# A change to a kernel

A Trainium2 kernel in raw Bass. Each change is traced through the code before it is run; then its result is given, and at the end why.

## The inputs

The reference program's inputs, by name, type and shape:

~~~text
L0_attn_x: float32 [2, 1024, 512]
L0_attn_log_decay: float32 [16]
L0_attn_Wq: float32 [512, 512]
L0_attn_Wk: float32 [512, 512]
L0_attn_Wv: float32 [512, 512]
L0_attn_Wo: float32 [512, 512]
L0_attn_Wg1: float32 [512, 32]
L0_attn_Wg2: float32 [32, 512]
L0_attn_norm_w: float32 [512]
L0_ffn_W1: float32 [2048, 512]
L0_ffn_W2: float32 [512, 2048]
L0_ffn_W3: float32 [2048, 512]
L1_attn_z: float32 [4, 512, 512]
L1_attn_W_bc: float32 [128, 512]
L1_attn_W_dt: float32 [512, 64]
L1_attn_b_dt: float32 [512]
L1_attn_A_log: float32 [512, 32]
L1_attn_D_param: float32 [512]
L1_ffn_w_gate_up: float32 [4096, 512]
L1_ffn_w_down: float32 [512, 2048]
~~~

## The kernel

This version passes the check below. Parts that the changes do not touch are left out, as marked.

~~~python
from contextlib import ExitStack
import concourse.bass as bass
from concourse import mybir
F32 = mybir.dt.float32
F32R = mybir.dt.float32r
BF16 = mybir.dt.bfloat16
I32 = mybir.dt.int32
ALU = mybir.AluOpType
ACT = mybir.ActivationFunctionType
P = 128
D = 512
KD = D // P
BATCH, SEQ = 2, 1024
TOK = BATCH * SEQ
TT = 512
# ... lines 16 to 18 left out
NH, HD = 16, 32
# ... lines 20 to 22 left out
NS = 32
# ... lines 24 to 36 left out
SLOTS = 3
# ... lines 38 to 40 left out
    def sb(self, name, shape, dt=F32):
        return self.ctx.enter_context(self.nc.sbuf_tensor(name, shape, dt))
    def ps(self, name, shape, dt=F32):
        return self.ctx.enter_context(self.nc.psum_tensor(name, shape, dt))
    def sem(self, name):
        return self.nc.alloc_semaphore(name)
# ... lines 47 to 52 left out
def attention_phase(nc, x, en, cn, w13b, w13x, x_dram, aw_d, ld_tok, ld_feat, ld_cols, wg1_d, wg2_d, nw_d, w2n, w2h):
    with ExitStack() as ctx:
        p = Prog(nc, ctx)
        const = p.sb("const", [P, CW])
        pre = p.sb("w_presplit_hi_lo", [P, SLOTS, 2, TT])
        early = pre[:, SLOTS - 1].rearrange("p a t -> p (a t)")
# ... lines 59 to 61 left out
        small = p.sb("attn_small", [P, NH + KD + KD + 1])
        ldt, ldf, nw = small[:, 0:NH], small[:, NH:NH + KD], small[:, NH + KD:NH + 2 * KD]
# ... lines 64 to 82 left out
        og, on = sig, sq
# ... lines 84 to 91 left out
        s_sm, s_early, s_const, s_aw = p.sem("attn_small_in"), p.sem("const_early_in"), p.sem("const_in"), [p.sem(f"attn_w{i}_in") for i in range(4)]
# ... lines 93 to 101 left out
        s_sc, s_pr = p.sem("scores_done"), p.sem("probs_ready")
# ... lines 103 to 105 left out
        s_bl, s_bs = ([p.sem(f"attn_presplit_{n}{b}") for b in range(SLOTS)] for n in ("in", "stored"))
        s_bh, s_bo = p.sem("attn_presplit_hi"), p.sem("attn_presplit_lo")
# ... lines 108 to 127 left out
        def by_dve(items):
            return sum(n in ("kT", "wo", "mb") for n in items)
        def taken(g):
            n = by_dve(ITEMS[:g + 1])
            return (s_dt, n) if by_dve(ITEMS[g:g + 1]) else (s_at, g + 1 - n)
# ... lines 133 to 155 left out
        with nc.Block() as block:
            @block.sync
            def _(sp):
# ... lines 159 to 186 left out
                def load_blocks(blocks):
                    for i in blocks:
                        if i >= SLOTS:
                            sp.wait_ge(s_bs[i % SLOTS], 16 * (i // SLOTS))
                        elif i == SLOTS - 1:
                            sp.wait_ge(s_dm, 1)
                        sp.dma_start(pre[:, i % SLOTS, 1], w13b[:, i // 2, i % 2]).then_inc(s_bl[i % SLOTS], 16)
                def store_blocks(blocks):
                    for i in blocks:
                        sp.wait_ge(s_bo, i + 1)
                        sp.dma_start(w13x[1, i // 2, :, :, i % 2], pre[:, i % SLOTS]).then_inc(s_bs[i % SLOTS], 16)
# ... lines 198 to 216 left out
                for b in range(SLOTS):
                    sp.wait_ge(s_bs[b], 16 * len(range(b, BLOCKS, SLOTS)))
            @block.tensor
            def _(pe):
                def body(rd):
# ... lines 222 to 251 left out
                    def sum_of_parts(name, parts):
                        out = bank(name)
                        pe.wait_ge(*rd.out(parts))
# ... lines 255 to 281 left out
                    def scores_of(c):
                        n = CPT * t + c
                        cs = slice(c * CH, (c + 1) * CH)
                        if not (rd.first and c == 0):
                            pe.wait_ge(s_pr, HPT * n)
# ... lines 287 to 312 left out
                    def from_chunk(c):
                        pe.wait_ge(s_pr, HPT * (CPT * t + c + 1))
# ... lines 315 to 379 left out
            def _(act):
                def weight_high(i):
                    act.wait_ge(s_aw[i], 16)
                    act.copy(aw_hi[:, i], raws[i % 2][:, :, :]).then_inc(s_wh, 1)
# ... lines 384 to 398 left out
                def body(rd):
# ... lines 400 to 404 left out
                    def blocks_high(blocks):
                        for i in blocks:
                            act.wait_ge(s_bl[i % SLOTS], 16 * (i // SLOTS + 1))
                            act.copy(pre[:, i % SLOTS, 0].bitcast(F32R), pre[:, i % SLOTS, 1]).then_inc(s_bh, 1)
# ... lines 409 to 435 left out
                    def high_of_normed():
                        act.wait_ge(s_pj, rd.base if rd.tail else rd.done("v", CPT - 1))
                        for k in range(KD):
                            act.wait_ge(s_on, KD * rd.prev + k + 2)
                            act.copy(onh[:, k], on[:, k]).then_inc(s_oh, 1)
# ... lines 441 to 448 left out
                    if not rd.first and not rd.tail:
                        act.wait_ge(s_pj, rd.base)
                        act.copy(xh[:, :, :], x[:, :, tok(t)]).then_inc(s_xh, 1)
                    if not rd.first:
                        blocks_high(beside_chunks(t))
                    if rd.first:
                        decays_of_features()
                        for k in range(KD):
                            act.wait_ge(s_x0[k], 16)
                            act.copy(xh[:, k], x[:, k, 0:TT]).then_inc(by_piece(k, s_xh, 1, p_xh)[0], 1)
                            act.wait_ge(s_w0[k], 16)
                            act.copy(aw_hi[:, 0, k], raws[0][:, k]).then_inc(by_piece(k, s_wh, 1, p_wh)[0], 1)
# ... lines 461 to 496 left out
                    act.copy(part[:, :], g1_ps).then_inc(s_g1, 1)
# ... lines 498 to 515 left out
            def _(pool):
                def blocks_low(blocks):
                    for i in blocks:
                        pool.wait_ge(s_bh, i + 1)
                        raw = pre[:, i % SLOTS, 1]
                        pool.tensor_tensor(raw.bitcast(F32R), raw, pre[:, i % SLOTS, 0], ALU.subtract).then_inc(s_bo, 1)
                def butterflies(j):
# ... lines 523 to 525 left out
                    for s in range(STAGES):
# ... lines 527 to 532 left out
                        pool.tensor_tensor(dst[:, :, 1], src[:, :, 0], src[:, :, 1], ALU.subtract).then_inc(s_bf, 1)
                for rd in ROUNDS[:NT]:
                    if not rd.first:
                        pool.wait_ge(s_xh, rd.t + 1)
                        for k in range(KD):
                            pool.tensor_tensor(xl[:, k], x[:, k, tok(rd.t)], xh[:, k].bitcast(F32),
                                               ALU.subtract).then_inc(s_xl, 1)
# ... lines 540 to 547 left out
            def _(dve):
# ... lines 549 to 554 left out
                for k in range(KD):
                    dve.wait_ge(*by_piece(k, s_xh, 1, p_xh))
                    dve.tensor_tensor(xl[:, k], x[:, k, 0:TT], xh[:, k].bitcast(F32), ALU.subtract)\
                       .then_inc(by_piece(k, s_xl, 1, p_xl)[0], 1)
                    dve.wait_ge(*by_piece(k, s_wh, 1, p_wh))
                    dve.tensor_tensor(aw_lo[:, 0, k], raws[0][:, k], aw_hi[:, 0, k].bitcast(F32), ALU.subtract)\
                       .then_inc(by_piece(k, s_wl, 1, p_wl)[0], 1)
                for i in range(1, 4):
                    dve.wait_ge(s_wh, i + 1)
                    dve.tensor_tensor(aw_lo[:, i], raws[i % 2][:, :, :], aw_hi[:, i].bitcast(F32), ALU.subtract).then_inc(s_wl, 1)
                dve.wait_ge(s_dexp, HPT * KD + KD + 2)
                dve.tensor_tensor(dmask[:, :, :, :].rearrange("p a b c -> p (a b) c"),
                                  dmask[:, :, :, :].rearrange("p a b c -> p (a b) c"),
                                  early[:, E_MASK:E_MASK + P].unsqueeze(1).to_broadcast([P, NH, CH]),
# ... lines 569 to 575 left out
                def body(rd):
# ... lines 577 to 583 left out
                    def centre_x():
                        dve.wait_ge(s_pj, rd.done("mb"))
                        for k in range(KD):
                            xt = x[:, k, tok(t - 2)]
                            dve.tensor_tensor(xt, xt, rd.bank("mb"), ALU.subtract)\
# ... lines 589 to 594 left out
                    def low_of_normed():
                        for k in range(KD):
                            dve.wait_ge(s_oh, KD * rd.prev + k + 1)
                            dve.tensor_tensor(onl[:, k], on[:, k], onh[:, k].bitcast(F32), ALU.subtract).then_inc(s_ol, 1)
# ... lines 599 to 611 left out
                    dve.tensor_tensor(qd[:, :, :].rearrange("p m (c i) -> p m c i", c=CPT),
                                      qT[:, :, :].rearrange("p m (c i) -> p m c i", c=CPT),
                                      qdec[:, :, :].unsqueeze(2).to_broadcast([P, KD, CPT, CH]),
# ... lines 615 to 617 left out
                    dve.tensor_tensor(st[:, :, :].rearrange("p m c -> p (m c)").bitcast(I32),
                                      st[:, :, :].rearrange("p m c -> p (m c)").bitcast(I32),
                                      live[:, t:t + 1].to_broadcast([P, KD * HD]),
# ... lines 621 to 637 left out
                    for c in range(CPT):
                        n = CPT * t + c
                        for j in range(HPT):
                            dve.wait_ge(s_sc, HPT * n + j + 1)
                            dve.tensor_tensor(pr[:, j], scores[:, j], dmask[:, j], ALU.mult).then_inc(s_pr, 1)
# ... lines 643 to 645 left out
                                                          in1=u_ps[:, m], op0=ALU.mult, op1=ALU.add)
                        mm.then_inc(s_st, 1)
                        dve.wait_ge(s_o, n + 1)
                        gated = sig[:, :, c * CH:(c + 1) * CH]
                        dve.scalar_tensor_tensor(out=gated, in0=gated, scalar=1.0, in1=o_ps[:, :, :],
                                                 op0=ALU.add, op1=ALU.mult).then_inc(s_og, 1)
                        dve.wait_ge(s_st, n + t + 2)
                for rd in ROUNDS:
                    body(rd)
QD = P // NS
QB = 32 // QD
JB = P // 32
SPO = JB * QB
# ... lines 659 to 664 stand in the diff
LAST_UNIT = 2 * NT * UNITS - 1
FIRST_TICK = -24
SCAN_TICK = 134
LAST_TICK = 2 * NT * PER_PASS + PIECES + 16
NORM_TILE = (2, 3, 0, 1, 0, 2, 3, 1, 0, 2, 1, 3, 2, 3)
NORM_TICK = (16, 28, 109, 205, 271, 301, 397, 460, 493, 526, 589, 658, 685, 781)
NORM_GAP = (0, 0, 0, 0, 0, 3, 0, 0, 3, 3, 3, 0, 3, 0)
NORM_SCRATCH = (1, 1, 0, 1, 1, 0, 1, 1, 0, 0, 1, 1, 0, 0)
PASSES_BEFORE_NORM = (0, 0, 1, 2, 2, 3, 4, 4, 5, 5, 6, 6, 7, 7)
NORM_WIDE = (2, 2, 2, 1, 1, 1, 1, 2, 1, 1, 1, 2, 2, 2)
NORM_BEFORE_FFN = (None, None, 0, 1, 4, 7, 9, 11)
NORM_AFTER_SCAN = NORM_BEFORE_FFN[NT:]
NORM_BEFORE_SCAN = (2, 3, 5, 6)
# ... lines 678 to 683 left out
PARTS_TICK = ((121, 139, 147, 155), (239, 247, 255, 263), (341, 349, 357, 365), (428, 436, 444, 452))
# ... lines 685 to 707 left out
PARTS_AT = at_tick_by_m(PARTS_TICK)
# ... lines 709 to 711 left out
PARTS_BEFORE_NORM = [sum(tick < b for row in PARTS_TICK for tick in row) for b in NORM_TICK]
EXP_TANH = "exp_and_others"
def down_at(tick):
    u, pos = divmod(tick, PIECES)
# ... lines 716 to 725 left out
def tile_of(o):
    return o // KD
def place(s):
    o, q = divmod(s, SPO)
    return o, q // JB, q % JB
def column(s):
    o, q = divmod(s, SPO)
    return (o % KD) * SPO + q
def carried(s):
    return tile_of(s // SPO) % TILES_PER_SEQ > 0
def keeps(s):
    return tile_of(s // SPO) % TILES_PER_SEQ < TILES_PER_SEQ - 1
def pairs_kept(s):
# ... lines 739 to 754 stand in the diff
        with ExitStack() as shared:
            q = Prog(nc, shared)
            soft_x = q.sb("soft_in_x_hi", [P, 2, KD, TT])
            delta_x = q.sb("delta_in_x_lo", [P, 2, KD, TT])
            sg = q.sb("silu_in_h_lo", [P, 4, TT])
        xh = p.sb("x_hi", [P, 2, KD, TT], F32R)
        xl = p.sb("x_lo", [P, 2, KD, TT], F32R)
        hl = p.sb("h_lo", [P, 4, TT], F32R)
        w13 = p.sb("w13", [P, W13, 2, 2, KD * P], F32R)
        w2 = p.sb("w2", [P, W2, 2, D], F32R)
# ... lines 765 to 772 stand in the diff
        wall = p.sb("w_rank_b_c", [P, KD, P])
        wdt = p.sb("w_dt", [RK, D])
        feat = p.sb("scan_feat", [P, 3 * KD])
        a = p.sb("a_neg", [P, KD * SPO])
# ... lines 777 to 787 stand in the diff
        eps = ones[:, P:P + 1]
        bdt, dskip, keep = feat[:, 0:KD], feat[:, KD:2 * KD], feat[:, 2 * KD:3 * KD]
        rbc = mean
        raw13 = [hc[:, 2 * b:2 * b + 2] for b in range(2)]
        raw2 = [hc[:, 4 + b] for b in range(2)]
        gate = p.ps("gate", [P, TT])
        up = p.ps("up", [P, TT])
        bank = p.ps("y_or_aux", [P, TT])
        da = p.ps("decay", [P, ND, TT])
        uu = p.ps("du_spread", [P, NU, TT])
        yb = p.ps("scan_y", [P, TT])
        s_const, s_a, s_cm, s_keep = (p.sem(n) for n in ("scan_const_in", "a_ready", "sum_weights_ready", "keep_ready"))
        s_g, s_u, s_th, s_sg, s_h, s_hh, s_hl, s_y, s_bank = (p.sem(n) for n in (
            "gate_done", "up_done", "tanh_done", "silu_done", "h_done", "h_hi", "h_lo", "y_done", "bank_taken"))
        s_raw13 = [p.sem(f"raw13_in{b}") for b in range(2)]
        s_raw2 = [p.sem(f"raw2_in{b}") for b in range(2)]
        s_hi13, s_lo13, s_hi2, s_lo2 = (p.sem(n) for n in ("w13_hi", "w13_lo", "w2_hi", "w2_lo"))
        s_st13 = [p.sem(f"w13_stored{b}") for b in range(W13)]
        s_st2 = [p.sem(f"w2_stored{b}") for b in range(W2)]
        s_in13 = [p.sem(f"w13_in{b}") for b in range(W13)]
        s_in2 = [p.sem(f"w2_in{b}") for b in range(W2)]
        s_bl, s_bh, s_bo, s_bs = (p.sem(f"presplit_{n}") for n in ("in", "hi", "lo", "stored"))
        s_m, s_c, s_q, s_v, s_r, s_x, s_xh, s_xl, s_out = (p.sem(f"norm_{n}") for n in (
            "mean", "centred", "squares", "var", "rstd", "x", "x_hi", "x_lo", "out"))
# ... lines 812 to 822 stand in the diff
            return divmod(unit // UNITS, NT)
        def squares_of(e):
            return soft_x[:, NORM_SCRATCH[e]]
        def soft_of(t):
            return soft_x[:, t % 2]
        def delta_of(t):
            return delta_x[:, t % 2]
        with nc.Block() as block:
            @block.sync
            def _(sp):
                def constants():
                    for place_, source in ((sel[:, :, :], sel_d), (ysel[:, :, :], ysel_d), (bsel[:, :], bsel_d),
                                           (wall[:, :, :], wall_d), (wdt[:, :], wdt_d), (feat[:, 0:2 * KD], fp_d),
# ... lines 836 to 848 left out
                def w2_store(idx):
                    sp.wait_ge(s_lo2, idx + 1)
                    sp.dma_start(w2x[0, idx], w2[:, idx % W2].bitcast(F32)).then_inc(s_st2[idx % W2], 16)
                def split_stored(sems, ring, idx):
                    layer, c = divmod(idx // NC // NT * NC + idx % NC, NC)
                    if not layer and idx < 2 * NC:
                        sp.wait_ge(sems[c % ring], 16 * (c // ring + 1))
                    if idx - ring < NC:
                        sp.wait_ge(sems[idx % ring], 16 * ((idx - ring) // ring + 1))
                    return layer, c
                def w13_load(idx):
                    sp.wait_ge(s_u, idx - W13 + 1)
                    layer, c = split_stored(s_st13, W13, idx)
                    sp.dma_start(w13[:, idx % W13].bitcast(F32), w13x[layer, c]).then_inc(s_in13[idx % W13], 16)
                def w2_load(idx):
                    sp.wait_ge(s_y, KD * (idx // HC - 1))
                    layer, c = split_stored(s_st2, W2, idx)
                    if layer:
                        sp.wait_ge(s_bs, 16 * NC)
                    sp.dma_start(w2[:, idx % W2].bitcast(F32), w2x[layer, c]).then_inc(s_in2[idx % W2], 16)
# ... lines 869 to 882 stand in the diff
                    sp.dma_start(parts_d[n], parts[:, :, :]).then_inc(s_wr, 16)
                    sp.wait_ge(s_ds, 16 * (n + 1))
# ... lines 885 to 894 stand in the diff
                    if s >= NR:
                        sp.wait_ge(s_da, s - NR + 2)
                    rows = delta_d[o, r * QD:(r + 1) * QD, j:j + 2].rearrange("d j t -> d (j t)")
                    sp.dma_start(dring[:, s % NR:s % NR + 2].rearrange("p j t -> p (j t)"),
                                 rows.unsqueeze(0).to_broadcast([NS, QD, 2 * TT])).then_inc(s_dr[pair % (NR // 2)], 16)
                def tile_out(e):
                    t = NORM_TILE[e]
                    for k in range(KD):
                        sp.wait_ge(s_x, KD * e + k + 1)
                        sp.dma_start(out[:, k, tok(t)], x[:, k, tok(t)]).then_inc(s_out, 16)
                raw13_load(0)
                raw13_load(1)
                raw2_load(0)
                raw2_load(1)
                constants()
                for tick in range(FIRST_TICK, LAST_TICK):
                    unit, pos = divmod(tick, PIECES)
                    if (tick + 20) % 6 == 0 and 2 <= (tick + 20) // 6 < NC:
                        raw13_load((tick + 20) // 6)
                    if (tick + 8) % 6 == 0 and 0 <= (tick + 8) // 6 < NC:
                        w13_store((tick + 8) // 6)
                    if (tick - 4) % 6 == 0 and 0 <= (tick - 4) // 6 < NC:
                        w2_store((tick - 4) // 6)
                    if (tick + 7) % 6 == 0 and 2 <= (tick + 7) // 6 < NC:
                        raw2_load((tick + 7) // 6)
                    if (tick + 11) % 6 == 0 and NC <= (tick + 11) // 6 < CHUNKS:
                        w13_load((tick + 11) // 6)
                    if pos < HC and NC <= HC * unit + pos < CHUNKS:
                        w2_load(HC * unit + pos)
                    if tick - 6 in PRE_AT:
                        pre_store(PRE_AT[tick - 6])
                    if tick in PRE_AT:
# ... lines 927 to 932 stand in the diff
                            stack_load(PARTS_AT[tick - 8][1])
                    s = tick - SCAN_TICK
# ... lines 935 to 940 stand in the diff
                    if step == 18 and 2 <= o + 1 < NO:
                        stack_load(o + 1)
                    for e in NORM_AT_END:
                        if tick == SCALE_TICK_END[e]:
                            tile_out(e)
                sp.wait_ge(s_out, 16 * NT * KD)
            @block.tensor
            def _(pe):
                def gate_up(unit, i, half):
                    c, branch, k = i // 4, i // 2 % 2, i % 2 * 2 + half
                    idx = HC * unit + c
                    f = unit // UNITS
# ... lines 953 to 985 left out
                def ffn(tick, half):
                    unit, pos = divmod(tick, PIECES)
                    if down_at(tick):
                        down(*down_at(tick), half)
                    elif pos % 3 != 2 and 0 <= unit <= LAST_UNIT:
                        gate_up(unit, pos - pos // 3, half)
                def mean_parts(e):
# ... lines 993 to 996 left out
                    if e in NORM_AFTER_SCAN:
                        pe.wait_ge(s_yo, KD * (t + 1))
# ... lines 999 to 1024 left out
                def states_of(t, i):
                    pe.wait_ge(s_bank, TURN["states", (t, i)])
                    r = slice(RK + i * NS, RK + (i + 1) * NS)
# ... lines 1028 to 1031 left out
                def bank_turn(tick, half):
                    if tick in MEAN_PARTS_AT and half == 0:
                        mean_parts(MEAN_PARTS_AT[tick])
                    if tick in MEAN_AT and half == (NORM_GAP[MEAN_AT[tick]] == 0):
                        mean_of(MEAN_AT[tick])
                    if tick in VAR_PARTS_AT and half == 0:
                        var_parts(VAR_PARTS_AT[tick])
                    if tick in VAR_AT and half == (NORM_GAP[VAR_AT[tick]] == 0):
                        var_of(VAR_AT[tick])
                    if tick in RANK_AT:
                        rank_of(RANK_AT[tick], half)
                    if tick in STATES_AT and half == 0:
                        states_of(*STATES_AT[tick])
                    if tick in DT_AT and half == 0:
# ... lines 1046 to 1066 stand in the diff
                    o, r, _ = place(s)
                    pe.wait_ge(s_hc, s + JB)
                    if r == 0 and o >= 1:
                        pe.wait_ge(s_yo, o)
                    for j in range(JB):
                        mm = pe.matmul(yb[j * 32:(j + 1) * 32, :], ysel[:, r, :], hc[:, (s + j) % NC_],
                                       start=(r == 0), stop=(r == QB - 1), skip_group_check=True,
                                       tile_position=(0, j * 32))
# ... lines 1075 to 1087 stand in the diff
                    if s >= LAG and (s - LAG) % JB == JB - 1 and s - LAG < STEPS:
                        sum_states((s - LAG) // JB)
                    ffn(tick, 1)
            @block.scalar
            def _(act):
                def a_neg():
                    act.wait_ge(s_const, 112)
                    act.activation(a[:, :], a[:, :], ACT.Exp).then_inc(s_a, 1)
                    act.wait_ge(s_a, 1)
                    act.mul(a[:, :], a[:, :], -1.0).then_inc(s_a, 1)
                def w13_high(idx):
                    act.wait_ge(s_raw13[idx % 2], 16 * (idx // 2 + 1))
                    if idx >= W13:
                        act.wait_ge(s_u, idx - W13 + 1)
                        act.wait_ge(s_st13[idx % W13], 16 * (idx // W13))
                    act.copy(w13[:, idx % W13, 0], raw13[idx % 2]).then_inc(s_hi13, 1)
                def w2_high(idx):
                    act.wait_ge(s_raw2[idx % 2], 16 * (idx // 2 + 1))
                    if idx >= W2:
                        act.wait_ge(s_y, KD * (idx // HC - 1))
                        act.wait_ge(s_st2[idx % W2], 16 * (idx // W2))
                    act.copy(w2[:, idx % W2, 0], raw2[idx % 2]).then_inc(s_hi2, 1)
                def pre_high(i):
# ... lines 1111 to 1117 stand in the diff
                        act.wait_ge(s_y, KD * (idx // HC - 1))
                    act.activation(sg[:, idx % 4], gate[:, :], ACT.Tanh, scale=0.5).then_inc(s_th, 1)
                def h_high(idx):
                    act.wait_ge(s_h, idx + 1)
                    act.copy(hh[:, idx % 4], sg[:, idx % 4]).then_inc(s_hh, 1)
                def mean_parts(e):
                    act.wait_ge(s_mp, e + 1)
                    if e:
                        act.wait_ge(s_x, KD * e)
                    act.mul(mean[:, :], bank[:, :], HD / D).then_inc(s_bank, 1)
                def mean_copy(e):
                    act.wait_ge(s_m, e + 1)
                    act.copy(mean[:, :], bank[:, :]).then_inc(s_bank, 1)
                def var_parts(e):
                    act.wait_ge(s_vp, e + 1)
                    act.mul(rstd[:, :], bank[:, :], HD / D).then_inc(s_bank, 1)
                def inverse_root(e):
                    act.preload_act_table_set(LOG_EXP)
                    act.wait_ge(s_v, e + 1)
                    act.activation(rstd[:, :], bank[:, :], ACT.Ln, bias=eps).then_inc(s_bank, 1)
                    act.wait_ge(s_bank, TURN["var", e] + 1)
                    act.activation(rstd[:, :], rstd[:, :], ACT.Exp, scale=-0.5).then_inc(s_r, 1)
                    act.preload_act_table_set(EXP_TANH)
                def square(e, k):
                    act.wait_ge(s_c, KD * e + k + 1)
                    if k == 0 and e:
# ... lines 1144 to 1149 stand in the diff
                        act.wait_ge(s_x, KD * NORM_BEFORE_FFN[f] + k + 1)
                    if f >= 2 and k == 0:
                        act.wait_ge(s_u, NC * (f - 1))
# ... lines 1153 to 1158 stand in the diff
                    act.copy(rbc[:, :], bank[:, :]).then_inc(s_bank, 1)
                def states_copy(t, i):
                    act.wait_ge(s_bc, 2 * t + i + 1)
                    if t >= 2:
                        act.wait_ge(s_hc, KD * SPO * (t - 1))
                    act.copy((brep, crep)[i][:, t % 2], bank[:, :]).then_inc(s_bank, 1)
                def dt_take(t, m):
                    act.wait_ge(s_dt, KD * t + m + 1)
                    if m == 0:
                        act.wait_ge(s_u, NC * (t + 1))
                    act.activation(soft_of(t)[:, m], bank[:, :], ACT.Abs, bias=bdt[:, m:m + 1]).then_inc(s_ab, 1)
                    act.activation(delta_of(t)[:, m], bank[:, :], ACT.Relu, bias=bdt[:, m:m + 1]).then_inc(s_bank, 1)
                def soft(t, ms):
                    n, part = KD * t + ms[-1] + 1, soft_of(t)[:, ms[0]:ms[-1] + 1]
                    act.wait_ge(s_ab, n)
                    act.activation(part, part, ACT.Exp, scale=-1.0).then_inc(s_ex, len(ms))
                    act.preload_act_table_set(LOG_EXP)
                    act.wait_ge(s_ex, n)
                    act.activation(part, part, ACT.Ln, bias=1.0).then_inc(s_so, len(ms))
                    act.preload_act_table_set(EXP_TANH)
                def part_high(t, m):
                    n = KD * t + m
# ... lines 1181 to 1190 stand in the diff
                        act.wait_ge(s_dr[pair % (NR // 2)], 16 * (pair // (NR // 2) + 1))
                    if s >= ND:
# ... lines 1193 to 1215 stand in the diff
                        mean_parts(MEAN_PARTS_AT[tick])
                    if tick in MEAN_AT:
                        mean_copy(MEAN_AT[tick])
                    if tick in VAR_PARTS_AT:
                        var_parts(VAR_PARTS_AT[tick])
                    if tick in VAR_AT:
                        inverse_root(VAR_AT[tick])
                    if tick in RANK_AT:
                        rank_copy(RANK_AT[tick])
                    if tick in STATES_AT:
                        states_copy(*STATES_AT[tick])
                    if tick in DT_AT:
                        dt_take(*DT_AT[tick])
# ... lines 1229 to 1232 left out
                    if s >= 4 and s % 2 == 0 and s - 4 < STEPS and keeps(s - 4):
                        carry(s - 4)
# ... lines 1235 to 1253 left out
                    if tick - 2 in PARTS_AT:
                        part_high(*PARTS_AT[tick - 2])
                    if tick - 5 in PARTS_AT:
                        part_mid(*PARTS_AT[tick - 5])
# ... lines 1258 to 1260 left out
            def _(dve):
                def x_low_of_first():
                    for k in range(KD):
                        dve.wait_ge(s_xh, k + 1)
                        dve.tensor_tensor(xl[:, 0, k], x[:, k, tok(0)], xh[:, 0, k].bitcast(F32),
                                          ALU.subtract).then_inc(s_xl, 1)
                def w13_low_of_first():
                    dve.wait_ge(s_hi13, 1)
                    dve.tensor_tensor(w13[:, 0, 1], raw13[0], w13[:, 0, 0].bitcast(F32),
                                      ALU.subtract).then_inc(s_lo13, 1)
# ... lines 1271 to 1283 left out
                def centre(e, k):
                    xt = x[:, k, tok(NORM_TILE[e])]
                    if k == 0:
                        dve.wait_ge(s_bank, TURN["mean", e] + 1)
                    dve.tensor_tensor(xt, xt, mean[:, :], ALU.subtract).then_inc(s_c, 1)
                def scale(e, k):
                    xt = x[:, k, tok(NORM_TILE[e])]
                    if k == 0:
                        dve.wait_ge(s_r, e + 1)
                    dve.tensor_tensor(xt, xt, rstd[:, :], ALU.mult).then_inc(s_x, 1)
                def step_size(t, m):
                    dve.wait_ge(s_so, KD * t + m + 1)
                    dve.wait_ge(s_bank, TURN["dt", (t, m)] + 1)
                    dve.tensor_tensor(delta_of(t)[:, m], delta_of(t)[:, m], soft_of(t)[:, m], ALU.add).then_inc(s_de, 1)
                def step_input(t, m):
# ... lines 1299 to 1311 stand in the diff
                    if s % JB == BY_POOL:
                        dve.wait_ge(s_dp, s // JB + 1)
                        data = dp[:, (s // JB) % 2]
                    else:
                        dve.wait_ge(s_db, by_dve(s) + 1)
                        data = db[:, by_dve(s) % NB]
                    if s >= NH:
                        dve.wait_ge(s_hc, s - NH + 1)
                        if keeps(s - NH):
                            dve.wait_ge(s_ca, pairs_kept(s - NH))
                    if carried(s):
                        dve.wait_ge(s_ca, pairs_kept(s - KD * SPO))
                        initial = last[:, column(s):column(s) + 1]
                    else:
                        initial = 0.0
                    dve.tensor_tensor_scan(hs[:, s % NH], da[:, s % ND], data, initial,
                                           ALU.mult, ALU.add).then_inc(s_hs, 1)
                def leave(o):
                    m = o % KD
                    xt = x[:, m, tok(tile_of(o))]
                    if o == 0:
                        dve.wait_ge(s_keep, 1)
                    dve.wait_ge(s_ys, QB * (o + 1))
                    dve.scalar_tensor_tensor(out=xt, in0=xt, scalar=keep[:, m:m + 1], in1=yb[:, :],
                                             op0=ALU.mult, op1=ALU.add).then_inc(s_yo, 1)
# ... lines 1337 to 1340 left out
                for tick in range(FIRST_TICK, LAST_TICK):
                    s = tick - SCAN_TICK
                    if 0 <= s < STEPS:
                        scan(s)
                    if 0 <= s + 1 < STEPS and (s + 1) % JB != BY_POOL:
# ... lines 1346 to 1352 left out
                    if s >= SPO and s % SPO == 7 and s // SPO <= NO:
                        leave(s // SPO - 1)
# ... lines 1355 to 1358 left out
                    if tick in PARTS_AT:
                        step_size(*PARTS_AT[tick])
                    if tick - 1 in PARTS_AT:
                        step_input(*PARTS_AT[tick - 1])
                    if tick == 30:
                        dve.wait_ge(s_const, 112)
                        dve.tensor_scalar(keep, dskip, 1.0, None, ALU.add).then_inc(s_keep, 1)
            @block.gpsimd
            def _(pool):
                def w13_low(idx):
                    pool.wait_ge(s_hi13, idx + 1)
                    if idx == 1:
                        pool.wait_ge(s_lo13, 1)
                    pool.tensor_tensor(w13[:, idx % W13, 1], raw13[idx % 2], w13[:, idx % W13, 0].bitcast(F32),
                                       ALU.subtract).then_inc(s_lo13, 1)
                def w2_low(idx):
                    pool.wait_ge(s_hi2, idx + 1)
                    pool.tensor_tensor(w2[:, idx % W2, 1], raw2[idx % 2], w2[:, idx % W2, 0].bitcast(F32),
# ... lines 1377 to 1383 stand in the diff
                                       ALU.subtract).then_inc(s_hl, 1)
                def x_low(f, k):
                    pool.wait_ge(s_xh, KD * f + k + 1)
                    if f == 1 and k == 0:
                        pool.wait_ge(s_xl, KD)
# ... lines 1389 to 1407 stand in the diff
                        pool.wait_ge(s_bank, TURN["states", (s // (KD * SPO), 1)] + 1)
                    pool.wait_ge(s_hs, s + 1)
                    if s >= NC_:
                        pool.wait_ge(s_ys, (s - NC_) // JB + 1)
                    pool.tensor_tensor(hc[:, s % NC_], hs[:, s % NH], crep[:, tile_of(s // SPO) % 2],
                                       ALU.mult).then_inc(s_hc, 1)
                for tick in range(FIRST_TICK, LAST_TICK):
                    s = tick - SCAN_TICK
                    if s == -1:
                        inject(0)
                        inject(1)
                    if 0 <= s - 1 < STEPS:
                        times_c(s - 1)
                    if s >= JB and s % JB == 0 and s // JB + 1 < STEPS // JB:
                        inject(s // JB + 1)
# ... lines 1423 to 1434 left out
                    if tick - 3 in PARTS_AT:
                        part_rest(*PARTS_AT[tick - 3])
                    if tick - 6 in PARTS_AT:
                        part_low(*PARTS_AT[tick - 6])
                    if tick - 4 in PRE_AT:
                        pre_low(PRE_AT[tick - 4])
def program(nc, x_d, en, cn, w2n, aw, ld_tok, ld_feat, ld_cols, wg1_d, wg2_d, nw_d, w13a, sel_d, ysel_d, bsel_d,
            wall_d, wdt_d, fp_d, al_d, w13b, w2b, out):
    w13x = nc.dram_tensor("w13_split", (2, NC, P, 2, 2, KD * P), F32, kind="Internal").ap()
    w2h = nc.dram_tensor("w2_hadamard", (P, HID // P, D), F32, kind="Internal").ap()
    with ExitStack() as ctx:
# ... lines 1446 to 1448 left out
        trunk_phase(nc, x, w13a, w2h, w13x, w2b, sel_d, ysel_d, bsel_d, wall_d, wdt_d, fp_d, al_d, out)
def kernel(**inputs):
# ... lines 1451 to 1456 left out
    def chunked(w1t, w3t):
        both = np.stack([rows(w1t), rows(w3t)], axis=1).reshape(P, 2, KD, NC, P)
# ... lines 1459 to 1475 left out
    pn, pd = i // QD, i % QD
    sel = np.zeros((3, 32, QB, P), ml_dtypes.bfloat16)
    ysel = np.zeros((P, QB, 32), f)
    for r in range(QB):
        sel[:, r * QD + pd, r, i] = 1
        ysel[i, r, r * QD + pd] = 1
    dd = (np.arange(KD)[:, None, None] * P + np.arange(JB)[None, None, :] * 32
          + np.arange(QB)[None, :, None] * QD).reshape(-1)
# ... lines 1484 to 1487 left out
    bsel[RK + NS + pn, i] = 1
    arrays = {
# ... lines 1490 to 1494 left out
        "attn_w": np.stack([rows(n[f"L0_attn_{w}"]) for w in ("Wq", "Wk", "Wv", "Wo")]),
        "ld_tok": np.ascontiguousarray(np.broadcast_to(ld, (P, NH))),
# ... lines 1497 to 1502 left out
        "selectors": sel.reshape(3 * 32, QB, P),
# ... lines 1504 to 1510 left out
        "w2b": rows(n["L1_ffn_w_down"].T),
    }
    nc = bacc.Bacc("TRN2", target_bir_lowering=False, num_devices=1)
    args = [nc.dram_tensor(f"in_{k}", a.shape, mybir.dt.from_np(a.dtype), kind="ExternalInput").ap()
            for k, a in arrays.items()]
    out = nc.dram_tensor("out_t", (P, KD, TOK), F32, kind="ExternalOutput").ap()
# ... lines 1517 to 1520 left out
~~~

## The check

Each version is built for the chip and then run in the instruction-level simulator with its race detector on. The run must end, and the outputs must be finite and agree with the reference within bounds. A version can fail by a data race, a semaphore race, a deadlock, NaN or inf, wrong values, a read of memory that it has not written, or a refusal by the build. The simulator fills memory that was never written with NaN and refuses most reads of bytes that still belong to an earlier tile.

## Change 1, to the kernel above

~~~diff
--- before.py
+++ after.py
@@ -659,6 +659,7 @@
 NO = NT * KD
 STEPS = NO * SPO
 BY_POOL = JB - 1
+PD = 32 * BY_POOL
 PIECES = 3 * KD
 PER_PASS = UNITS * PIECES
 CHUNKS = 2 * NT * NC
@@ -739,16 +740,12 @@
     return sum(keeps(2 * i) for i in range(s // 2 + 1))
 def by_dve(s):
     return s - s // JB
-def spread_turn(s):
-    quad, j = divmod(s, JB)
-    if j == BY_POOL:
-        return JB * quad - 3 if quad else 0
-    return JB * quad + 2 + j - (quad == STEPS // JB - 1)
 def trunk_phase(nc, x, w13a, w2a, w13x, w2b, sel_d, ysel_d, bsel_d, wall_d, wdt_d, fp_d, al_d, out):
     w2x = nc.dram_tensor("w2_split", (2, NC, P, 2, D), F32, kind="Internal").ap()
-    parts_d = nc.dram_tensor("delta_x_parts", (NO, P, 3, TT), BF16, kind="Internal").ap()
+    parts_d = nc.dram_tensor("delta_x_parts", (NO, PD, 3, TT), BF16, kind="Internal").ap()
+    du_d = nc.dram_tensor("delta_x", (NO, QD, QB, TT), F32, kind="Internal").ap()
     delta_d = nc.dram_tensor("delta", (NO, QB * QD, JB, TT), F32, kind="Internal").ap()
-    ND, NU, NB, NH, NC_, NR, LAG = 2, 2, 2, 6, 7, 6, 5
+    ND, NU, NB, NH, NC_, NR, NP, LAG = 2, 2, 2, 6, 7, 6, 3, 5
     W13, W2 = 3, 4
     with ExitStack() as ctx:
         p = Prog(nc, ctx)
@@ -765,8 +762,8 @@
         hh = p.sb("h_hi", [P, 4, TT], F32R)
         mean = p.sb("mean_or_rank", [P, TT])
         rstd = p.sb("rstd", [P, TT])
-        parts = p.sb("delta_x_parts_out", [P, 3, TT], BF16)
-        pre = p.sb("w_presplit", [P, 3, TT])
+        parts = p.sb("delta_x_parts_out", [PD, 3, TT], BF16)
+        pre = p.sb("w2_presplit", [P, 2, TT])
         sel = p.sb("selectors", [3 * 32, QB, P], BF16)
         ysel = p.sb("sum_selectors", [P, QB, 32])
         bsel = p.sb("state_selectors", [P, P])
@@ -777,11 +774,11 @@
         ones = p.sb("sum_weights_eps", [P, P + 1])
         brep = p.sb("b_rep", [P, 2, TT])
         crep = p.sb("c_rep", [P, 2, TT])
-        stk = p.sb("stack", [3 * 32, 2, JB, TT], BF16)
+        stk = p.sb("stack", [3 * 32, 2, BY_POOL, TT], BF16)
         dring = p.sb("delta_on_states", [P, NR, TT])
         db = p.sb("d_b", [P, NB, TT])
         dp = p.sb("d_b_by_pool", [P, 2, TT])
-        us = p.sb("du_copied", [P, TT])
+        pring = p.sb("delta_x_on_states", [P, NP, TT])
         hs = p.sb("h_states", [P, NH, TT])
         hc = p.sb("h_times_c", [P, NC_, TT])
         last = p.sb("h_last", [P, KD * SPO])
@@ -812,11 +809,12 @@
         s_mp, s_vp = p.sem("norm_mean_parts"), p.sem("norm_var_parts")
         s_rm, s_bc, s_dt, s_ab, s_ex, s_so, s_de, s_du, s_p0, s_p1, s_p2, s_p3 = (p.sem(f"prep_{n}") for n in (
             "rank_mm", "states_mm", "dt_mm", "abs", "exp", "soft", "delta", "du", "high", "rest", "mid", "low"))
-        s_wr, s_ds = p.sem("parts_stored"), p.sem("delta_stored")
+        s_wr, s_ds, s_dx = p.sem("parts_stored"), p.sem("delta_stored"), p.sem("delta_x_stored")
+        s_pr = [p.sem(f"delta_x_on_states{b}_in") for b in range(NP)]
         s_dr = [p.sem(f"delta_on_states{b}_in") for b in range(NR // 2)]
         s_ld = [p.sem(f"stack_in{b}") for b in range(2)]
-        s_uu, s_da, s_db, s_hs, s_hc, s_ys, s_yo, s_ca, s_us, s_dp = (p.sem(f"scan_{n}") for n in (
-            "du_spread", "decay", "db", "h", "hc", "ysum", "yout", "carry", "du_copied", "db_by_pool"))
+        s_uu, s_da, s_db, s_hs, s_hc, s_ys, s_yo, s_ca, s_dp = (p.sem(f"scan_{n}") for n in (
+            "du_spread", "decay", "db", "h", "hc", "ysum", "yout", "carry", "db_by_pool"))
         def loads(idx, ring):
             return (idx - NC) // ring + 1
         def layer_tile(unit):
@@ -869,14 +867,28 @@
                 def pre_load(c):
                     if c:
                         sp.wait_ge(s_bo, c)
-                    sp.dma_start(pre[:, 0], w2b[:, c]).then_inc(s_bl, 16)
+                    sp.dma_start(pre[:, 1], w2b[:, c]).then_inc(s_bl, 16)
                 def pre_store(c):
                     sp.wait_ge(s_bo, c + 1)
-                    sp.dma_start(w2x[1, c], pre[:, 1:3]).then_inc(s_bs, 16)
+                    sp.dma_start(w2x[1, c], pre[:, :]).then_inc(s_bs, 16)
                 def delta_store(t, m):
                     n = KD * t + m
                     sp.wait_ge(s_de, n + 1)
                     sp.dma_start(delta_d[n].rearrange("d j t -> j d t"), delta_of(t)[:, m]).then_inc(s_ds, 16)
+                def delta_x_store(t, m):
+                    n = KD * t + m
+                    sp.wait_ge(s_du, n + 1)
+                    if n:
+                        sp.wait_ge(s_dx, 16 * n)
+                    sp.dma_start(du_d[n].rearrange("d r t -> r d t"), soft_of(t)[PD:P, m]).then_inc(s_dx, 16)
+                def delta_x_load(quad):
+                    o, r = divmod(quad, QB)
+                    if r == 0 or quad < NP:
+                        sp.wait_ge(s_dx, 16 * (o + 1))
+                    if quad >= NP:
+                        sp.wait_ge(s_dp, quad - NP + 1)
+                    sp.dma_start(pring[:, quad % NP], du_d[o, :, r].unsqueeze(0).to_broadcast([NS, QD, TT]))\
+                      .then_inc(s_pr[quad % NP], 16)
                 def parts_store(t, m):
                     n = KD * t + m
                     sp.wait_ge(s_p3, n + 1)
@@ -885,10 +897,10 @@
                 def stack_load(o):
                     sp.wait_ge(s_wr, 16 * (o + 1))
                     if o >= 2:
-                        sp.wait_ge(s_uu, SPO * (o - 1) + 1)
+                        sp.wait_ge(s_uu, BY_POOL * QB * (o - 1))
                     for i in range(3):
                         sp.dma_start(stk[i * 32:(i + 1) * 32, o % 2],
-                                     parts_d[o, :, i].rearrange("(j d) t -> d j t", j=JB)).then_inc(s_ld[o % 2], 16)
+                                     parts_d[o, :, i].rearrange("(j d) t -> d j t", j=BY_POOL)).then_inc(s_ld[o % 2], 16)
                 def delta_load(pair):
                     s = 2 * pair
                     o, r, j = place(s)
@@ -927,6 +939,7 @@
                         pre_load(PRE_AT[tick])
                     if tick - 2 in PARTS_AT:
                         delta_store(*PARTS_AT[tick - 2])
+                        delta_x_store(*PARTS_AT[tick - 2])
                     if tick - 8 in PARTS_AT:
                         parts_store(*PARTS_AT[tick - 8])
                         if PARTS_AT[tick - 8] in ((0, 0), (0, 1)):
@@ -935,6 +948,12 @@
                     if s == -4:
                         for pair in range(NR // 2):
                             delta_load(pair)
+                        for quad in range(NP):
+                            delta_x_load(quad)
+                    if s >= 0 and s % JB == 2 and s // JB + NP + 1 < STEPS // JB:
+                        if s == 2:
+                            delta_x_load(NP)
+                        delta_x_load(s // JB + NP + 1)
                     if s >= 0 and s % 2 == 1 and s + NR - 1 < STEPS:
                         delta_load((s + NR - 1) // 2)
                     o, step = divmod(tick - SCAN_TICK, SPO)
@@ -1046,21 +1065,11 @@
                         dt_of(*DT_AT[tick])
                 def spread_input(s):
                     o, r, j = place(s)
-                    i = spread_turn(s)
-                    if s % SPO in (BY_POOL, 0):
+                    i = by_dve(s)
+                    if s % SPO == 0:
                         pe.wait_ge(s_ld[o % 2], 48 * (o // 2 + 1))
-                    if i == 2:
-                        pe.wait_ge(s_us, 1)
-                    elif i == 3:
-                        pe.wait_ge(s_us, 2)
-                    elif i > 3:
-                        quad, turn = divmod(i - NU - 2, JB)
-                        if turn == BY_POOL and quad + 3 > STEPS // JB:
-                            pe.wait_ge(s_db, by_dve(JB * quad + JB) + 1)
-                        elif turn == BY_POOL:
-                            pe.wait_ge(s_us, quad + 3)
-                        else:
-                            pe.wait_ge(s_db, by_dve(JB * quad + turn) + 1)
+                    if i >= NU:
+                        pe.wait_ge(s_db, i - NU + 1)
                     pe.matmul(uu[:, i % NU], sel[:, r, :], stk[:, o % 2, j]).then_inc(s_uu, 1)
                 def sum_states(quad):
                     s = JB * quad
@@ -1075,13 +1084,8 @@
                     mm.then_inc(s_ys, 1)
                 for tick in range(FIRST_TICK, LAST_TICK):
                     s = tick - SCAN_TICK
-                    if s == -1:
-                        spread_input(BY_POOL)
-                        spread_input(JB + BY_POOL)
                     if 0 <= s + 1 < STEPS and (s + 1) % JB != BY_POOL:
                         spread_input(s + 1)
-                    if 0 <= s and s % JB == 2 and s + 2 * JB + 1 < STEPS:
-                        spread_input(s + 2 * JB + 1)
                     bank_turn(tick, 0)
                     ffn(tick, 0)
                     bank_turn(tick, 1)
@@ -1111,7 +1115,7 @@
                     act.wait_ge(s_bl, 16 * i + 16)
                     if i:
                         act.wait_ge(s_bs, 16 * i)
-                    act.copy(pre[:, 1].bitcast(F32R), pre[:, 0]).then_inc(s_bh, 1)
+                    act.copy(pre[:, 0].bitcast(F32R), pre[:, 1]).then_inc(s_bh, 1)
                 def tanh(idx):
                     act.wait_ge(s_g, idx + 1)
                     if idx >= 4:
@@ -1144,6 +1148,7 @@
                         act.wait_ge(s_v, e)
                         act.wait_ge(s_u, NC * PASSES_BEFORE_NORM[e])
                         act.wait_ge(s_p3, PARTS_BEFORE_NORM[e])
+                        act.wait_ge(s_dx, 16 * PARTS_BEFORE_NORM[e])
                     act.activation(squares_of(e)[:, k], x[:, k, tok(NORM_TILE[e])], ACT.Square).then_inc(s_q, 1)
                 def x_high(f, k):
                     if f >= 2:
@@ -1153,6 +1158,7 @@
                         if f < 2 + NT:
                             act.wait_ge(s_p3, KD * (f - 1))
                             act.wait_ge(s_ds, 16 * KD * (f - 1))
+                            act.wait_ge(s_dx, 16 * KD * (f - 1))
                     act.copy(xh[:, f % 2, k], x[:, k, tok(f % NT)]).then_inc(s_xh, 1)
                 def rank_copy(t):
                     act.wait_ge(s_rm, t + 1)
@@ -1181,10 +1187,10 @@
                     act.wait_ge(s_du, n + 1)
                     if n:
                         act.wait_ge(s_wr, 16 * n)
-                    act.copy(parts[:, 0], soft_of(t)[:, m]).then_inc(s_p0, 1)
+                    act.copy(parts[:, 0], soft_of(t)[0:PD, m]).then_inc(s_p0, 1)
                 def part_mid(t, m):
                     act.wait_ge(s_p1, KD * t + m + 1)
-                    act.copy(parts[:, 1], soft_of(t)[:, m]).then_inc(s_p2, 1)
+                    act.copy(parts[:, 1], soft_of(t)[0:PD, m]).then_inc(s_p2, 1)
                 def decay(s):
                     pair = s // 2
                     if s % 2 == 0:
@@ -1193,23 +1199,12 @@
                         act.wait_ge(s_hs, s - ND + 1)
                     act.activation(da[:, s % ND], dring[:, s % NR], ACT.Exp,
                                    scale=a[:, column(s):column(s) + 1]).then_inc(s_da, 1)
-                def copy_input(quad):
-                    i = spread_turn(JB * quad + BY_POOL)
-                    act.wait_ge(s_uu, i + 1)
-                    if quad:
-                        act.wait_ge(s_dp, quad)
-                    act.copy(us[:, :], uu[:, i % NU]).then_inc(s_us, 1)
                 def carry(s):
                     act.wait_ge(s_hs, s + 2)
                     act.copy(last[:, column(s):column(s) + 2], hs[:, s % NH:s % NH + 2, TT - 1]).then_inc(s_ca, 1)
                 act.preload_act_table_set(EXP_TANH)
                 for tick in range(FIRST_TICK, LAST_TICK):
                     s = tick - SCAN_TICK
-                    if s == -1:
-                        copy_input(0)
-                        copy_input(1)
-                    if 0 <= s < STEPS and s % JB == BY_POOL and s // JB + 2 < STEPS // JB:
-                        copy_input(s // JB + 2)
                     if 0 <= s + 1 < STEPS:
                         decay(s + 1)
                     if tick in MEAN_PARTS_AT:
@@ -1299,13 +1294,13 @@
                     dve.wait_ge(s_de, KD * t + m + 1)
                     dve.tensor_tensor(soft_of(t)[:, m], delta_of(t)[:, m], x[:, m, tok(t)], ALU.mult).then_inc(s_du, 1)
                 def inject(s):
-                    i = spread_turn(s)
+                    i = by_dve(s)
                     if s % (KD * SPO) == 0:
                         dve.wait_ge(s_bank, TURN["states", (s // (KD * SPO), 0)] + 1)
                     dve.wait_ge(s_uu, i + 1)
-                    if by_dve(s) >= NB:
+                    if i >= NB:
                         dve.wait_ge(s_hs, s - 1 if s % JB else s - 2)
-                    dve.tensor_tensor(db[:, by_dve(s) % NB], uu[:, i % NU], brep[:, tile_of(s // SPO) % 2],
+                    dve.tensor_tensor(db[:, i % NB], uu[:, i % NU], brep[:, tile_of(s // SPO) % 2],
                                       ALU.mult).then_inc(s_db, 1)
                 def scan(s):
                     dve.wait_ge(s_da, s + 1)
@@ -1377,7 +1372,7 @@
                                        ALU.subtract).then_inc(s_lo2, 1)
                 def pre_low(i):
                     pool.wait_ge(s_bh, i + 1)
-                    pool.tensor_tensor(pre[:, 2].bitcast(F32R), pre[:, 0], pre[:, 1], ALU.subtract).then_inc(s_bo, 1)
+                    pool.tensor_tensor(pre[:, 1].bitcast(F32R), pre[:, 1], pre[:, 0], ALU.subtract).then_inc(s_bo, 1)
                 def h_low(idx):
                     pool.wait_ge(s_hh, idx + 1)
                     pool.tensor_tensor(hl[:, idx % 4], sg[:, idx % 4], hh[:, idx % 4].bitcast(F32),
@@ -1389,19 +1384,19 @@
                     pool.tensor_tensor(xl[:, f % 2, k], x[:, k, tok(f % NT)],
                                        xh[:, f % 2, k].bitcast(F32), ALU.subtract).then_inc(s_xl, 1)
                 def part_rest(t, m):
-                    rest = soft_of(t)[:, m]
+                    rest = soft_of(t)[0:PD, m]
                     pool.wait_ge(s_p0, KD * t + m + 1)
                     pool.tensor_tensor(rest, rest, parts[:, 0], ALU.subtract).then_inc(s_p1, 1)
                 def part_low(t, m):
                     pool.wait_ge(s_p2, KD * t + m + 1)
-                    pool.tensor_tensor(parts[:, 2], soft_of(t)[:, m], parts[:, 1], ALU.subtract).then_inc(s_p3, 1)
+                    pool.tensor_tensor(parts[:, 2], soft_of(t)[0:PD, m], parts[:, 1], ALU.subtract).then_inc(s_p3, 1)
                 def inject(quad):
-                    pool.wait_ge(s_us, quad + 1)
+                    pool.wait_ge(s_pr[quad % NP], 16 * (quad // NP + 1))
                     if JB * quad % (KD * SPO) == 0:
                         pool.wait_ge(s_bank, TURN["states", (JB * quad // (KD * SPO), 0)] + 1)
                     if quad >= 2:
                         pool.wait_ge(s_hs, JB * (quad - 1))
-                    pool.tensor_tensor(dp[:, quad % 2], us[:, :], brep[:, tile_of(JB * quad // SPO) % 2],
+                    pool.tensor_tensor(dp[:, quad % 2], pring[:, quad % NP], brep[:, tile_of(JB * quad // SPO) % 2],
                                        ALU.mult).then_inc(s_dp, 1)
                 def times_c(s):
                     if s % (KD * SPO) == 0:
~~~

### Trace

1. The diff, hunk by hunk.
- `PD = 96` is new.
- `spread_turn` goes; `parts_d` shrinks to 96 rows; DRAM `du_d` (16,4,8,512) and `NP = 3` are new.
- `parts` becomes [96,3,512]; `pre` becomes [128,2,512].
- `stk` holds 3 j's instead of 4; `us` goes; `pring` [128,3,512] arrives.
- Semaphores: `s_us` goes; `s_dx` and `s_pr[0..2]` arrive.
- SP: `pre_load` targets slot 1, `pre_store` sends both slots; `delta_x_store` and `delta_x_load` are new; `stack_load` has a new count and `j=BY_POOL`; the tick loop calls the new functions.
- PE: `spread_input` is indexed by `by_dve`; the Pool spreads go.
- ACT: `pre_high` has swapped slots; `s_dx` waits in `square` and `x_high`; parts copies cover 0:96; `copy_input` goes.
- DVE: `inject` uses `by_dve`. Pool: `pre_low` runs in place; parts cover 0:96; `inject` reads `pring`.

2. Sizes. SPO=32, NO=16, STEPS=512, 128 quads. Per partition: `pre` −2048, `stk` 8192→6144, `us` −2048, `pring` +6144, and `parts` unchanged, so the net is 0 bytes. Semaphores rise by 3. No space question follows.

3. Addressing of `du_d`. The source `soft_of(t)[PD:P, m]` has partition 96+4r+d, and `du_d[n].rearrange("d r t -> r d t")` enumerates r, d in that order. Thus `du_d[n,d,r]` holds channel 96+4r+d. The load broadcasts `du_d[o,:,r]` over 32 states, so partition 4n+d gets channel d, matching `pn, pd = i // QD, i % QD`. Step s=4·quad+3 needs j=3, channel 96+4r+d. The values agree.

4. Is `soft` stable while the DMA reads rows 96..127? `step_input` writes it and gives `s_du`, and the store waits for `s_du >= n+1`. `part_rest` now writes only `soft_of(t)[0:PD, m]`, so those rows stay put. Later writers: `x_high` f=2 reuses slot 0 after `s_dx >= 64`, f=3 slot 1 after 128, f=5 after 256. `dt_take(2,0)` writes slot 0 after `s_u >= NC*3`, that is after pass 2, whose `x_high` had waited. `square` waits 16·PARTS_BEFORE_NORM: at norm tick 271, eight parts (last at 263, stored at SP tick 265), so 128 is reachable. These waits close the reuse.

5. `delta_x_load` order. At s=-4 (tick 130) quads 0,1,2 wait `s_dx >= 16`; the store for n=0 is issued at tick 123. At s=2 quads 3 and 4 load, at s=6 quad 5, and the last is s//4=123, quad 127. Each quad appears once. At o=1 (a=4, tick 152) the wait is 32 and n=1 was stored at tick 141; o=4 at tick 248 needs n=4, stored at 241; o=12 at tick 504 needs n=12, stored at 430. Stores come first on SP, so nothing waits on a later SP line.

6. Can a `pring` slot be overwritten while read, or its semaphore be met by two DMAs? Quad q waits `s_dp >= q-2`, meaning `inject(q-3)` has finished, and that inject waited `s_pr[q%3] >= 16*((q-3)//3+1)`. One DMA per slot is in flight. `s_dx` is likewise serialised by `sp.wait_ge(s_dx, 16 * n)`.

7. Could SP hang there? At s=6 quad 5 needs `s_dp >= 3`, hence `inject(2)` at Pool s=4, hence `s_hs >= 4`. Scans 0..3 need `dring` steps 0..3, loaded at s=-4, and `dp(0)`, from quad 0. In general s=4a+2 needs scans through 4a−1, whose loads went out earlier. No cycle.

8. `spread_input`. `by_dve` gives s=0,1,2,4,5 → i=0,1,2,3,4, consecutive. With i≥2 PE waits `s_db >= i-1`, the DVE inject that read slot i−2, so PE and DVE stay off the same `uu` bank. DVE waits `s_uu >= i+1`. `stack_load(o)` waits `24*(o-1)`: o=2 gives 24, exactly all spreads of output 0; o=15 gives 336, all of 0..13. The removed waits on `s_us` and the BY_POOL `s_ld` wait served spreads that no longer exist; the first spread of each output (s%32==0) still waits on `s_ld`. `stk[:, o % 2, j]` sees j 0..2 only, and `parts_d` rows are (j d) with j=3, so shapes match.

9. `pre` values. Load puts raw in slot 1; `pre_high` writes hi into slot 0 after `s_bl >= 16*i+16` and `s_bs >= 16*i`; `pre_low` writes slot 1 := slot 1 − slot 0 after `s_bh`. The store writes [hi, lo] to `w2x[1, c]`, the former order.

10. Question: is slot 1 free when the next load writes it? The old load wrote slot 0, which the store (`pre[:, 1:3]`) never read, so `s_bo >= c` sufficed. Now the store reads `pre[:, :]`, slot 1 included. For c=1: SP runs `pre_store(0)`, which waits `s_bo >= 1` and issues a DMA reading slots 0 and 1, ending with `s_bs=16`. Then `pre_load(1)` runs `sp.wait_ge(s_bo, c)` with c=1, already met, and issues a DMA writing `pre[:, 1]`. Nothing in `pre_load` waits for `s_bs >= 16`.

11. Could another wait order the two? `s_bo >= c` follows `pre_low(c-1)`, which follows `pre_high(c-1)`, which waited `s_bs >= 16*(c-1)`: stores 0..c−2 only. The wait for store c−1 is in `pre_high(c)`, and that also waits `s_bl >= 16*c+16`, the completion of the very load in question. `w2_load` waits `16*NC` only for layer 1, after all the stores. So for a middle c=5, store 4 reads and load 5 writes with no chain.

12. Does the shared SP queue order them? The Trainium skill's DMA page says descriptors of one queue start in order but are pipelined, that a later one's completion shows only that an earlier one has finished reading, that nothing orders DMAs across the 16 engines, and that the completion semaphore is the ordering available. That does not keep the load's write behind the store's read. PRE_AT's spacing is left out, yet spacing in ticks is not a wait. The attention phase's ring instead waits `s_bs[i % SLOTS]` before reloading a slot.

13. Weighing. The new `pring`, `du_d` and spread paths are closed by their waits. The shrunken `pre` leaves `pre_store(c-1)` reading slot 1 against `pre_load(c)` writing it on every schedule, for each c≥1. The expected first failure is a data race on `w2_presplit`; the remaining doubt is whether a read followed by a write on one queue counts as ordered.

Verdict before the run: it fails with a data race (chance of passing: 13 in 100).

### Result

The version passed the check. It also gave the right result on a Trainium2 chip.

## Why change 1 passed

A near version failed with a semaphore race:

~~~text
SemaphoreRace: SP (I-3916) waits for semaphore $229 delta_x_stored >= 32, which can be met by SP (I-3873) (incremented it to 32) and also by SP (I-3907) (incremented it to 48): on hardware the wait may pass after either.
~~~

From that version to this one:

~~~diff
--- before.py
+++ after.py
@@ -879,4 +879,6 @@
                     n = KD * t + m
                     sp.wait_ge(s_du, n + 1)
+                    if n:
+                        sp.wait_ge(s_dx, 16 * n)
                     sp.dma_start(du_d[n].rearrange("d r t -> r d t"), soft_of(t)[PD:P, m]).then_inc(s_dx, 16)
                 def delta_x_load(quad):
~~~

The version holds although its new `s_dx` counter is shared by sixteen stores. `delta_x_load` for quad 8 waits `16 * (o + 1)` = 32 at tick 152, but SP issues the stores for n = 0, 1, 2 at ticks 123, 141 and 149. Store 0 had landed before store 1 was issued, since the loads at tick 130 wait for 16, but in the near version stores 1 and 2 could be in flight together, so 32 might be reached by I-3873 or, as the message says, by I-3907 as well.

Here `sp.wait_ge(s_dx, 16 * n)` issues store 2 only after 32 has arrived, so only store 1 can bring the count to 32. That a wait races when an increment it did not count can help to meet it comes from the message; the DMA page gives the chip side, two DMAs in flight sharing one semaphore.

The other tight place is `pre[:, 1]`, read by `pre_store(c-1)` and rewritten by `pre_load(c)`. What orders them is likely the SP queue: both transfers span 128 partitions, so the Trainium skill's DMA page gives k = 16 and the same engine per partition, and it says a later descriptor's completion means an earlier one in that queue has finished reading. A read followed by a write needs just that. No message names this pair.

The trace in hindsight. Steps 12 and 13 went wrong; step 13 carried the conclusion of step 12 into the verdict of a race on every schedule. Step 12 cited that a later completion shows "only that an earlier one has finished reading" and concluded "That does not keep the load's write behind the store's read". For a store that reads slot 1 and a later load that writes it, finished reading is the order needed; the page's warning concerns a DMA that reads what an earlier one writes.

It also assumed that "nothing orders DMAs across the 16 engines" applied, without checking shapes: `pre[:, :]`, `w2x[1, c]`, `w2b[:, c]` and `pre[:, 1]` all have 128 outermost, so each partition's read and write fall on one engine. `pre_store` stands before `pre_load` within a tick of the SP loop; that store c-1 is issued before load c also needs entries of PRE_AT at least six ticks apart, and those are not printed.

Steps 10 and 11 are right that no wait on `s_bs` orders the pair. Step 6 correctly closed the `s_dx` risk with the line that the near version lacks. The ticks, counts and `by_dve` indices of steps 4, 5 and 8 recount correctly.

To carry over. When a DMA load reuses a buffer that an earlier DMA store on the same issuing queue reads, check direction, queue and partition-to-engine split before calling it a race. When several DMAs count on one semaphore, check that each increment an intermediate wait does not count is ordered after that wait or after the increments it counts.
